# A change to a kernel

A Trainium2 kernel in Tile for eight cores. Each change is traced through the code before it is run; then its result is given, and at the end why.

## The inputs

From the reference program:

~~~python
kernel_name = 'mk_seq_preln_d1_jaxref_r4_1f2186'
~~~

The reference program's inputs, by name, type and shape, before any split over the cores:

~~~text
L0_attn_x: bfloat16 [1, 4096, 512]
L0_attn_A_log: bfloat16 [512, 16]
L0_attn_D: bfloat16 [512]
L0_attn_x_proj_w: bfloat16 [160, 512]
L0_attn_dt_proj_w: bfloat16 [512, 128]
L0_attn_dt_proj_b: bfloat16 [512]
L0_ffn_router_logits: bfloat16 [512, 8]
L0_ffn_gating_einsum: bfloat16 [8, 2, 512, 512]
L0_ffn_linear: bfloat16 [8, 512, 512]
L0_ffn_per_expert_scale: bfloat16 [8]
L0_ffn_router_scale: bfloat16 [512]
~~~

## The kernel

This version passes the check below.

~~~python
import concourse.tile as tile
import concourse.bass as bass
from concourse import mybir
F32 = mybir.dt.float32
BF = mybir.dt.bfloat16
OP = mybir.AluOpType
AF = mybir.ActivationFunctionType
AX = mybir.AxisListType
ET = mybir.EngineType
G = [list(range(8))]
MESH = ("core_a", "core_b", "hbm")
CH = [128, 128, 128, 128]
NC = len(CH)
WARM = 14
BASE = [8 * sum(CH[:c]) for c in range(NC)]
def input_shard_spec():
    return {
        "L0_attn_A_log": (MESH, None),
        "L0_ffn_gating_einsum": (MESH, None, None, None),
    }
def kernel(tc, ins, outs):
    nc = tc.nc
    x = ins["L0_attn_x"]
    out = outs[0]
    pid = nc.sync.partition_id()
    dld = [nc.dram_tensor(f"dld{c}", [64, 8, n], F32) for c, n in enumerate(CH)]
    bcd = [nc.dram_tensor(f"bcd{c}", [32, 8, n], F32) for c, n in enumerate(CH)]
    rud = [nc.dram_tensor(f"rud{c}", [128, 8, n], BF) for c, n in enumerate(CH)]
    yrd = [nc.dram_tensor(f"yrd{c}", [n, 8, 64], F32) for c, n in enumerate(CH[:-1])]
    ogd = [nc.dram_tensor(f"ogd{c}", [n, 8, 512], BF) for c, n in enumerate(CH)]
    with tc.sbuf_pool(name="w", bufs=1) as W, tc.sbuf_pool(name="sc", bufs=2) as A:
        early_cm = tc.sbuf_pool(name="early", bufs=1)
        E = early_cm.__enter__()
        xbs = {}
        wx = E.tile([128, 512], BF, name="wx")
        wbc = E.tile([32, 512], BF, name="wbc")
        wdt = E.tile([128, 4, 128], BF, name="wdt")
        bt = W.tile([8, 2, 64], BF, name="bt")
        gl = E.tile([128, 8, 512], BF, name="gl")
        dbc = W.tile([128, 512], BF, name="dbc")
        alog = E.tile([8, 128], BF, name="alog")
        rw = E.tile([128, 4, 8], BF, name="rw")
        rs = E.tile([4, 128], BF, name="rs")
        pes = W.tile([128, 8], BF, name="pes")
        def ldx(c):
            n = CH[c]
            xbs[c] = A.tile([128, 512], BF, name="xb")
            nc.sync.dma_start(out=xbs[c][0:n], in_=x[0, bass.ds(pid * n + BASE[c], n), :])
        nc.scalar.dma_start(out=wx[:], in_=ins["L0_attn_x_proj_w"][0:128, :])
        nc.scalar.dma_start(out=alog[:], in_=ins["L0_attn_A_log"].rearrange("(j d) n -> j (d n)", j=8))
        nc.scalar.dma_start(out=wdt[:], in_=ins["L0_attn_dt_proj_w"].rearrange("(a p) r -> p a r", p=128))
        ldx(0)
        nc.sync.dma_start(out=wbc[:], in_=ins["L0_attn_x_proj_w"][128:160, :])
        for k in range(2):
            nc.sync.dma_start(out=bt[:, k, :], in_=ins["L0_attn_dt_proj_b"].rearrange("(s d) -> s d", s=8))
        nc.sync.dma_start(out=gl[:], in_=ins["L0_ffn_gating_einsum"][0].rearrange("g (a p) f -> p (g a) f", p=128))
        nc.sync.dma_start(out=dbc[:], in_=ins["L0_attn_D"][:].partition_broadcast(128))
        ldx(1)
        nc.sync.dma_start(out=rw[:], in_=ins["L0_ffn_router_logits"].rearrange("(a p) e -> p a e", p=128))
        nc.sync.dma_start(out=rs[:], in_=ins["L0_ffn_router_scale"].rearrange("(a p) -> a p", p=128))
        nc.sync.dma_start(out=pes[:], in_=ins["L0_ffn_per_expert_scale"][:].partition_broadcast(128))
        nhalf = W.tile([128, 1], F32, name="nhalf")
        idb = W.tile([128, 128], BF, name="idb")
        idf = W.tile([128, 128], F32, name="idf")
        seld = W.tile([128, 8, 128], BF, name="seld")
        idd = W.tile([128, 2, 128], BF, name="idd")
        sel32 = W.tile([128, 4, 32], F32, name="sel32")
        nc.vector.memset(nhalf[:], -0.5)
        kw = dict(allow_small_or_imprecise_dtypes=True)
        it = E.tile([128, 128], F32, name="it")
        it3 = E.tile([128, 8, 8, 16], BF, name="it3")
        it2 = E.tile([128, 2, 2, 64], F32, name="it2")
        it5 = E.tile([128, 4, 32], F32, name="it5")
        t1 = E.tile([128, 1024], BF, name="t1")
        t2 = E.tile([128, 128], F32, name="t2")
        pre = W.tile([128, 1], F32, name="pre")
        def consts1():
            nc.scalar.activation(pre[:], nhalf[:], AF.Softplus)
            nc.gpsimd.iota(it[:], pattern=[[-1, 128]], base=0, channel_multiplier=1, **kw)
            nc.gpsimd.iota(it3[:], pattern=[[-8, 8], [-1, 8], [0, 16]], base=0, channel_multiplier=1, **kw)
            nc.gpsimd.iota(it2[:], pattern=[[-64, 2], [0, 2], [-1, 64]], base=0, channel_multiplier=1, **kw)
            nc.gpsimd.iota(it5[:], pattern=[[128, 4], [-16, 32]], base=0, channel_multiplier=1, **kw)
            nc.vector.tensor_scalar(idf[:], it[:], 0.0, None, OP.is_equal)
            nc.vector.tensor_copy(idb[:], idf[:])
        def consts2():
            i3 = it3[:].rearrange("p a b c -> p (a b c)")
            nc.vector.tensor_scalar(t1[:], i3, 0.0, None, OP.is_equal)
            nc.vector.scalar_tensor_tensor(seld[:].rearrange("p a b -> p (a b)"), i3, 64.0, t1[:], OP.is_equal, OP.add)
            nc.vector.tensor_scalar(idd[:], it2[:].rearrange("p a b c -> p a (b c)"), 0.0, None, OP.is_equal)
            i5 = it5[:].rearrange("p a b -> p (a b)")
            nc.vector.tensor_scalar(t2[:], i5, 0.0, None, OP.is_ge)
            nc.vector.scalar_tensor_tensor(sel32[:].rearrange("p a b -> p (a b)"), i5, 15.0, t2[:], OP.is_le, OP.mult)
        wxT = W.tile([128, 4, 128], BF, name="wxT")
        wbcT = W.tile([128, 4, 32], BF, name="wbcT")
        wdtT = W.tile([128, 8, 2, 64], BF, name="wdtT")
        asc = W.tile([128, 8], F32, name="asc")
        rwf = W.tile([128, 4, 8], F32, name="rwf")
        wg = W.tile([128, 8, 4, 1024], BF, name="wg")
        hlast = W.tile([128, 8], F32, name="hlast")
        rec0 = E.tile([128, 8, 2 * CH[0]], BF, name="rec0")
        yrl = W.tile([128, 8, 64], F32, name="yrl")
        shared = [d[:] for d in dld + bcd + rud + yrd + ogd] + [wg[:].rearrange("p r a h -> p (r a h)"), rec0[:].rearrange("p a b -> p (a b)"), yrl[:].rearrange("p a b -> p (a b)")]
        cc_cm = tc.collective(replica_groups=G, shared_outs=shared, sems=5 * NC + 4)
        cc = cc_cm.__enter__()
        sems = list(cc.sems)
        def exchange(dst, src, **kw):
            sem = sems.pop()
            inc = cc.remote_dma_broadcast_einops(dst, src, remote_sem=sem, **kw)
            cc.wait_inc(sem, inc, acquire=[dst])
        A2A = dict(rearrange="R P S F -> S P R F")
        AG = dict(repeat="R p f -> S p R f")
        with tc.psum_pool(name="qps", bufs=1) as Q:
            def bank(tag, shape, dt=F32):
                return Q.tile(shape, dt, name=tag, bufs=2 if tag == "gp" else 1)
            xds, recus, BCs = {}, {}, {}
            sent = set()
            def prologue(c):
                n = CH[c]
                def ps(shape, dt=F32):
                    return bank("tk", shape, dt)
                st = A.tile([128, 6], F32, name="st")
                mv = A.tile([128, 2], F32, name="mv")
                rstd = A.tile([128, 1], F32, name="rstd")
                xc = xbs[c][0:n]
                nc.vector.bn_stats(st[0:n], xc)
                nc.vector.bn_aggr(mv[0:n], st[0:n])
                nc.vector.tensor_scalar(rstd[0:n], mv[0:n, 1:2], 1e-5, None, OP.add)
                yield
                nc.gpsimd.tensor_tensor(rstd[0:n], rstd[0:n], nhalf[0:n], OP.pow)
                yield
                yield "dve"
                u = A.tile([128, 512], F32, name="u", bufs=1)
                uh = A.tile([128, 512], BF, name="uh", bufs=1)
                ul = A.tile([128, 512], BF, name="ul", bufs=1)
                nc.vector.tensor_scalar(u[0:n], xc, mv[0:n, 0:1], rstd[0:n], OP.subtract, OP.mult)
                yield
                nc.scalar.copy(uh[0:n], u[0:n])
                yield
                uT = A.tile([128, 4, 2, n], BF, name="uT", bufs=1)
                def tr(k, src):
                    tp = ps([128, 4, n], BF)
                    for a in range(4):
                        nc.tensor.transpose(tp[:, a, :], src[0:n, a * 128:(a + 1) * 128], idb[0:n, 0:n])
                    return tp
                yield "tk"
                tp = tr(0, uh)
                yield
                nc.scalar.copy(uT[:, :, 0, :], tp[:])
                rel()
                yield "dve"
                nc.vector.tensor_sub(ul[0:n], u[0:n], uh[0:n])
                yield "tk"
                tp = tr(1, ul)
                yield
                nc.scalar.copy(uT[:, :, 1, :], tp[:])
                rel()
                xd = A.tile([128, 512], F32, name="xd", bufs=3)
                nc.gpsimd.tensor_mul(xd[0:n], u[0:n], dbc[0:n])
                yield
                nc.gpsimd.tensor_add(xd[0:n], xd[0:n], xc)
                xds[c] = xd
                def proj(dst, w):
                    for k in range(2):
                        for a in range(4):
                            nc.tensor.matmul(dst[:], w[:, a, :], uT[:, a, k, :], start=(a + k == 0), stop=(a + k == 4))
                yield "tk"
                ps_r = ps([128, n])
                proj(ps_r, wxT)
                yield
                drh = A.tile([128, n], BF, name="drh", bufs=1)
                drl = A.tile([128, n], BF, name="drl", bufs=1)
                nc.scalar.copy(drh[:], ps_r[:])
                yield "dve"
                nc.vector.tensor_sub(drl[:], ps_r[:], drh[:])
                rel()
                yield "tk"
                ps_b = ps([32, n])
                proj(ps_b, wbcT)
                yield
                paybc = A.tile([32, n], F32, name="paybc", bufs=1)
                nc.scalar.copy(paybc[:], ps_b[:])
                rel()
                yield
                exchange(bcd[c][:], paybc[:], **AG)
                sp = A.tile([128, 8, n], F32, name="sp", bufs=1)
                payu = A.tile([128, 8, n], BF, name="payu", bufs=1)
                for hf in range(2):
                    yield "tk"
                    yield "pre"
                    p = ps([128, 4, n])
                    for i in range(4):
                        s = 4 * hf + i
                        nc.tensor.matmul(p[:, i, :], bt[:].rearrange("p a b -> p (a b)"), idb[0:8, s:s + 1].broadcast_to([8, n]), start=True, stop=False)
                        lw = wdtT[:, s].rearrange("p a b -> p (a b)")
                        nc.tensor.matmul(p[:, i, :], lw, drh[:], start=False, stop=False)
                        nc.tensor.matmul(p[:, i, :], lw, drl[:], start=False, stop=True)
                    yield "exp"
                    nc.scalar.activation(sp[:, 4 * hf:4 * hf + 4, :], p[:], AF.Softplus)
                    rel()
                for hf in range(2):
                    yield "tk"
                    pu = ps([128, 4, n])
                    for i in range(4):
                        s = 4 * hf + i
                        for k in range(2):
                            nc.tensor.matmul(pu[:, i, :], idd[:, s % 2, :], uT[:, s // 2, k, :], start=(k == 0), stop=(k == 1))
                    sl = slice(4 * hf, 4 * hf + 4)
                    yield "dve"
                    nc.vector.tensor_mul(payu[0:64, sl, :], sp[0:64, sl, :], pu[0:64])
                    nc.vector.tensor_mul(sp[64:128, sl, :], sp[64:128, sl, :], pu[64:128])
                    rel()
                    yield
                    nc.scalar.copy(payu[64:128, sl, :], sp[64:128, sl, :])
                    if hf == 0:
                        exchange(dld[c][:], sp[0:64], **A2A)
                for hf in range(2):
                    sl = slice(4 * hf, 4 * hf + 4)
                    yield "dve"
                    nc.vector.tensor_sub(payu[64:128, sl, :], sp[64:128, sl, :], payu[64:128, sl, :])
                yield
                exchange(rud[c][:], payu[:], **A2A)
                sent.add(c)
            def pro01(c, extra):
                n = CH[c]
                t_u0, t_u1, t_r, t_p0, t_p1, t_d0, t_d1, t_b = (
                    ("gp", "gp", "up", "tk", "up", "gp", "gp", "tk") if c == 0 else ("y", "acc", "y", "du", "du", "y", "acc", "y"))
                st = A.tile([128, 6], F32, name="st")
                mv = A.tile([128, 2], F32, name="mv")
                rstd = A.tile([128, 1], F32, name="rstd")
                xc = xbs[c][0:n]
                nc.vector.bn_stats(st[0:n], xc)
                nc.vector.bn_aggr(mv[0:n], st[0:n])
                nc.vector.tensor_scalar(rstd[0:n], mv[0:n, 1:2], 1e-5, None, OP.add)
                yield
                nc.gpsimd.tensor_tensor(rstd[0:n], rstd[0:n], nhalf[0:n], OP.pow)
                yield
                u = A.tile([128, 512], F32, name="u" if c == 0 else "u2", bufs=1)
                uh = A.tile([128, 512], BF, name="uh" if c == 0 else "ob", bufs=1)
                ul = A.tile([128, 512], BF, name="ul" if c == 0 else "u2b", bufs=1 if c == 0 else 2)
                nc.vector.tensor_scalar(u[0:n], xc, mv[0:n, 0:1], rstd[0:n], OP.subtract, OP.mult)
                yield
                nc.scalar.copy(uh[0:n], u[0:n])
                yield
                uT = A.tile([128, 4, 2, n], BF, name="uT" if c == 0 else "yt", bufs=1)
                def tr(tag, src):
                    tp = bank(tag, [128, 4, n], BF)
                    for a in range(4):
                        nc.tensor.transpose(tp[:, a, :], src[0:n, a * 128:(a + 1) * 128], idb[0:n, 0:n])
                    return tp
                tp0 = tr(t_u0, uh)
                nc.vector.tensor_sub(ul[0:n], u[0:n], uh[0:n])
                extra()
                yield
                nc.scalar.copy(uT[:, :, 0, :], tp0[:])
                tp1 = tr(t_u1, ul)
                yield
                nc.vector.tensor_copy(uT[:, :, 1, :], tp1[:])
                yield
                def proj(dst, w):
                    for k in range(2):
                        for a in range(4):
                            nc.tensor.matmul(dst[:], w[:, a, :], uT[:, a, k, :], start=(a + k == 0), stop=(a + k == 4))
                ps_r = bank(t_r, [128, n])
                proj(ps_r, wxT)
                yield
                drh = A.tile([128, n], BF, name="drh", bufs=1) if c == 0 else A.tile([128, n], BF, name="ge")
                drl = A.tile([128, n], BF, name="drl", bufs=1) if c == 0 else A.tile([128, n], BF, name="ub")
                nc.scalar.copy(drh[:], ps_r[:])
                def pum(pu, hf):
                    for i in range(4):
                        s = 4 * hf + i
                        for k in range(2):
                            nc.tensor.matmul(pu[:, i, :], idd[:, s % 2, :], uT[:, s // 2, k, :], start=(k == 0), stop=(k == 1))
                def dt(tag, hf):
                    p = bank(tag, [128, 4, n])
                    for i in range(4):
                        s = 4 * hf + i
                        nc.tensor.matmul(p[:, i, :], bt[:].rearrange("p a b -> p (a b)"), idb[0:8, s:s + 1].broadcast_to([8, n]), start=True, stop=False)
                        lw = wdtT[:, s].rearrange("p a b -> p (a b)")
                        nc.tensor.matmul(p[:, i, :], lw, drh[:], start=False, stop=False)
                        nc.tensor.matmul(p[:, i, :], lw, drl[:], start=False, stop=True)
                    return p
                sl = [slice(0, 4), slice(4, 8)]
                if c == 0:
                    pu = [bank(t_p0, [128, 4, n])[:], None]
                else:
                    pu2 = Q.tile([128, 8, n], F32, name="du")
                    pu = [pu2[:, 0:4, :], pu2[:, 4:8, :]]
                pum(pu[0], 0)
                yield
                nc.vector.tensor_sub(drl[:], ps_r[:], drh[:])
                yield
                d0 = dt(t_d0, 0)
                yield
                sp = A.tile([128, 8, n], F32, name="sp", bufs=1) if c == 0 else A.tile([128, 8, n], F32, name="Y", bufs=3)
                du = A.tile([128, 8, n], F32, name="Y", bufs=3)
                pay = A.tile([128, 8, 2, n], BF, name="X", bufs=5)
                d1 = dt(t_d1, 1)
                nc.scalar.activation(sp[:, sl[0], :], d0[:], AF.Softplus)
                yield
                if c == 0:
                    pu[1] = bank(t_p1, [128, 4, n])[:]
                pum(pu[1], 1)
                nc.vector.tensor_mul(du[:, sl[0], :], sp[:, sl[0], :], pu[0])
                if c == 0:
                    nc.scalar.copy(pay[:, sl[0], 0, :], sp[:, sl[0], :])
                nc.scalar.activation(sp[:, sl[1], :], d1[:], AF.Softplus)
                yield
                nc.scalar.copy(pay[:, sl[0], 1, :], du[:, sl[0], :])
                nc.vector.tensor_mul(du[:, sl[1], :], sp[:, sl[1], :], pu[1])
                if c == 0:
                    nc.gpsimd.tensor_sub(pay[64:128, sl[0], 0, :], sp[64:128, sl[0], :], pay[64:128, sl[0], 0, :])
                    nc.scalar.copy(pay[:, sl[1], 0, :], sp[:, sl[1], :])
                ps_b = bank(t_b, [32, n])
                proj(ps_b, wbcT)
                yield
                nc.scalar.copy(pay[:, sl[1], 1, :], du[:, sl[1], :])
                nc.vector.tensor_sub(pay[64:128, sl[0], 1, :], du[64:128, sl[0], :], pay[64:128, sl[0], 1, :])
                paybc = A.tile([32, n], F32, name="paybc", bufs=1) if c == 0 else A.tile([32, n], F32, name="ac")
                nc.vector.tensor_copy(paybc[:], ps_b[:])
                if c == 0:
                    nc.gpsimd.tensor_sub(pay[64:128, sl[1], 0, :], sp[64:128, sl[1], :], pay[64:128, sl[1], 0, :])
                yield
                nc.vector.tensor_sub(pay[64:128, sl[1], 1, :], du[64:128, sl[1], :], pay[64:128, sl[1], 1, :])
                exchange(bcd[c][:], paybc[:], **AG)
                yield
                if c == 0:
                    exchange(rec0[:], pay[:].rearrange("p s k t -> p s (k t)"), **A2A)
                else:
                    exchange(dld[c][:], sp[0:64], **A2A)
                    exchange(rud[c][:], pay[:, :, 1, :], **A2A)
                sent.add(c)
                yield
                xd = A.tile([128, 512], F32, name="xd", bufs=3)
                nc.gpsimd.tensor_mul(xd[0:n], u[0:n], dbc[0:n])
                nc.gpsimd.tensor_add(xd[0:n], xd[0:n], xc)
                xds[c] = xd
            def ldbc(c):
                T = 8 * CH[c]
                r = []
                if c:
                    recus[c] = A.tile([128, 8, CH[c]], BF, name="recu")
                    nc.sync.dma_start(out=recus[c][:], in_=rud[c][:])
                for k in range(2):
                    t = A.tile([128, T], F32, name="Bq" if k == 0 else "Cq")
                    nc.sync.dma_start(out=t[:], in_=bcd[c][16 * k:16 * k + 16].rearrange("p r t -> p (r t)").unsqueeze(0).broadcast_to([8, 16, T]))
                    r.append(t)
                BCs[c] = r
            sm = {}
            def wprep1():
                tq = Q.tile([128, 2048], BF, name="du")
                sm[0] = tq
                for a in range(4):
                    nc.tensor.transpose(tq[:, a * 128:(a + 1) * 128], wx[:, a * 128:(a + 1) * 128], idb[:])
                for a in range(4):
                    nc.tensor.transpose(tq[:, 512 + a * 128:512 + (a + 1) * 128], wdt[:, a, :], idb[:])
                for a in range(4):
                    nc.tensor.transpose(tq[:, 1024 + a * 32:1024 + (a + 1) * 32], wbc[:, a * 128:(a + 1) * 128], idb[0:32, 0:32])
                nc.tensor.transpose(tq[:, 1152:1160], alog[:], idb[0:8, 0:8])
            rsT = E.tile([128, 4], F32, name="rsT")
            alT = E.tile([128, 8], F32, name="alT")
            def wprep2():
                tq = sm[0]
                nc.scalar.copy(wxT[:].rearrange("p a b -> p (a b)"), tq[:, 0:512])
                for k in range(2):
                    nc.vector.tensor_copy(wdtT[:, :, k, :], tq[:, 512:1024].rearrange("p (s d) -> p s d", s=8))
                nc.vector.tensor_copy(wbcT[:].rearrange("p a b -> p (a b)"), tq[:, 1024:1152])
                nc.vector.tensor_copy(alT[:], tq[:, 1152:1160])
            def wprep3():
                tr_ = bank("tk", [128, 4], BF)
                nc.tensor.transpose(tr_[:], rs[:], idb[0:4, 0:4])
                nc.vector.tensor_scalar(rsT[:], tr_[:], float(512.0 ** -0.5), None, OP.mult)
                nc.scalar.activation(asc[:], alT[:], AF.Exp)
                nc.vector.tensor_scalar(asc[:], asc[:], -1.0, None, OP.mult)
                for a in range(4):
                    nc.vector.tensor_scalar(rwf[:, a, :], rw[:, a, :], rsT[:, a:a + 1], None, OP.mult)
            wgT = E.tile([128, 4, 1024], BF, name="wgT")
            def wgate(a):
                tpu = bank("gp", [128, 1024], BF)
                for m in range(8):
                    nc.tensor.transpose(tpu[:, m * 128:(m + 1) * 128], gl[:, m, a * 128:(a + 1) * 128], idb[:])
                nc.vector.tensor_copy(wgT[:, a, 0:512], tpu[:, 0:512])
                nc.scalar.copy(wgT[:, a, 512:1024], tpu[:, 512:1024])
            def wsend(a):
                exchange(wg[:, :, a, :], wgT[:, a, :], **AG)
            steps = [(c, j) for c in range(NC) for j in range(8)]
            X, Y, DU, DL, yps = {}, {}, {}, {}, {}
            def ld(s):
                if s >= len(steps):
                    return
                c, j = steps[s]
                T = 8 * CH[c]
                X[s] = A.tile([128, T], F32, name="X", bufs=5)
                if c == 0:
                    return
                nc.sync.dma_start(out=X[s][:], in_=dld[c][8 * j:8 * j + 8].rearrange("p r t -> p (r t)").unsqueeze(1).broadcast_to([8, 16, T]))
            def duB(s):
                if s >= len(steps):
                    return
                c, j = steps[s]
                n = CH[c]
                DU[s] = Q.tile([128, 8 * n], F32, name="du")
                if c == 0:
                    DL[s] = []
                    for g in range(2):
                        p = bank("gp", [128, 4 * n])
                        nc.tensor.matmul(p[:], seld[:, j, :], rec0[:, 4 * g:4 * g + 4, 0:n], start=True, stop=True)
                        DL[s].append(p)
                    for g in range(2):
                        nc.tensor.matmul(DU[s][:, g * 4 * n:(g + 1) * 4 * n], seld[:, j, :], rec0[:, 4 * g:4 * g + 4, n:2 * n], start=True, stop=True)
                    for g in range(2):
                        nc.scalar.activation(X[s][:, g * 4 * n:(g + 1) * 4 * n], DL[s][g][:], AF.Exp, scale=asc[:, j:j + 1])
                    return
                for g in range(2):
                    nc.tensor.matmul(DU[s][:, g * 4 * n:(g + 1) * 4 * n], seld[:, j, :], recus[c][:, 4 * g:4 * g + 4, :], start=True, stop=True)
            def ex(s):
                if s >= len(steps):
                    return
                c, j = steps[s]
                if c == 0:
                    return
                nc.scalar.activation(X[s][:], X[s][:], AF.Exp, scale=asc[:, j:j + 1])
            def db(s):
                if s >= len(steps):
                    return
                c, j = steps[s]
                Y[s] = A.tile([128, 8 * CH[c]], F32, name="Y", bufs=3)
                nc.vector.tensor_mul(Y[s][:], DU[s][:], BCs[c][0][:])
            def sc(s):
                c, j = steps[s]
                T = 8 * CH[c]
                nc.vector.tensor_tensor_scan(Y[s][:], X[s][:], Y[s][:], 0.0 if c == 0 else hlast[:, j:j + 1], OP.mult, OP.add)
            def hl(s):
                if s < 0:
                    return
                c, j = steps[s]
                T = 8 * CH[c]
                if c < NC - 1:
                    nc.scalar.copy(hlast[:, j:j + 1], Y[s][:, T - 1:T])
            def pm(s):
                c, j = steps[s]
                nc.gpsimd.tensor_mul(X[s][:], Y[s][:], BCs[c][1][:])
            def ns(s):
                if s < 0:
                    return
                c, j = steps[s]
                n = CH[c]
                if j == 0:
                    yps[c] = Q.tile([128, 2, 2 * n], F32, name="y")
                for g in range(4):
                    nc.tensor.matmul(yps[c][32 * g:32 * g + 32, j // 4, :], sel32[:, j % 4, :], X[s][:, g * 2 * n:(g + 1) * 2 * n],
                                     start=(j % 4 == 0), stop=(j % 4 == 3), tile_position=(0, 32 * g), skip_group_check=True)
            M = {}
            def post(c):
                n = CH[c]
                ysb = A.tile([128, 2, 2 * n], F32, name="u2T", bufs=1)
                nc.scalar.copy(ysb[:], yps[c][:])
                yield "tk"
                yT = bank("tk", [128, 2, 2, 128])
                for jh in range(2):
                    for tb in range(2):
                        nc.tensor.transpose(yT[0:n, jh, tb, :], ysb[:, jh, tb * n:(tb + 1) * n], idf[:])
                yield
                yt = A.tile([128, 8, 64], F32, name="yt", bufs=1)
                for jh in range(2):
                    nc.scalar.copy(yt[0:n, :, jh * 32:(jh + 1) * 32].rearrange("p (g t) c -> p t g c", t=2),
                                   yT[0:n, jh].rearrange("p t (g c) -> p t g c", g=4))
                rel()
                yield
                if c < NC - 1:
                    yr = A.tile([128, 8, 64], F32, name="yr", bufs=1)
                    exchange(yrd[c][:], yt[0:n], **A2A)
                    for _ in range(5):
                        yield
                    nc.sync.dma_start(out=yr[0:n], in_=yrd[c][:])
                    for _ in range(3):
                        yield
                else:
                    yr = yrl
                    exchange(yr[0:n], yt[0:n], **A2A)
                    for _ in range(4):
                        yield
                x1 = A.tile([128, 512], F32, name="x1")
                st = A.tile([128, 6], F32, name="st")
                mv = A.tile([128, 2], F32, name="mv")
                rstd = A.tile([128, 1], F32, name="rstd")
                r2 = A.tile([128, 1], F32, name="r2")
                yield "dve"
                nc.vector.tensor_add(x1[0:n], yr[0:n].rearrange("p a b -> p (a b)"), xds[c][0:n])
                nc.vector.bn_stats(st[0:n], x1[0:n])
                nc.vector.bn_aggr(mv[0:n], st[0:n])
                nc.vector.tensor_scalar(rstd[0:n], mv[0:n, 1:2], 1e-5, None, OP.add)
                yield
                nc.gpsimd.tensor_tensor(rstd[0:n], rstd[0:n], nhalf[0:n], OP.pow)
                yield
                yield "dve"
                u2 = A.tile([128, 512], F32, name="u2", bufs=1)
                nc.vector.tensor_scalar(u2[0:n], x1[0:n], mv[0:n, 0:1], rstd[0:n], OP.subtract, OP.mult)
                nc.vector.tensor_mul(r2[0:n], mv[0:n, 1:2], rstd[0:n])
                nc.vector.tensor_mul(r2[0:n], r2[0:n], rstd[0:n])
                nc.vector.tensor_scalar(r2[0:n], r2[0:n], 1e-6, None, OP.add)
                yield "tk"
                nc.gpsimd.tensor_tensor(r2[0:n], r2[0:n], nhalf[0:n], OP.pow)
                tps = bank("tk", [128, 4, n])
                for a in range(4):
                    nc.tensor.transpose(tps[:, a, :], u2[0:n, a * 128:(a + 1) * 128], idf[0:n, 0:n])
                yield
                u2T = A.tile([128, 4, n], F32, name="u2T", bufs=1)
                u2b = A.tile([128, 4, n], BF, name="u2b")
                nc.scalar.copy(u2T[:], tps[:])
                nc.scalar.copy(u2b[:], tps[:])
                rel()
                yield "tk"
                lps = bank("tk", [128, 8])
                for a in range(4):
                    nc.tensor.matmul(lps[0:n], u2T[:, a, :], rwf[:, a, :], start=(a == 0), stop=(a == 3))
                yield "dve"
                lg = A.tile([128, 16], F32, name="lg")
                mx = A.tile([128, 8], F32, name="mx")
                nm = A.tile([128, 1], F32, name="nm")
                rep = A.tile([128, 16], F32, name="rep")
                exx = A.tile([128, 8], F32, name="exx")
                wt = A.tile([128, 8], F32, name="wt")
                sm = A.tile([128, 1], F32, name="sm")
                nc.vector.memset(lg[0:n, 8:16], -3e38)
                nc.vector.tensor_scalar(lg[0:n, 0:8], lps[0:n], r2[0:n], None, OP.mult)
                rel()
                nc.vector.max(mx[0:n], lg[0:n, 0:8])
                nc.vector.tensor_scalar(nm[0:n], mx[0:n, 0:1], -1.0, None, OP.mult)
                nc.vector.memset(mx[0:n, 2:8], -3e38)
                nc.vector.match_replace(rep[0:n], mx[0:n], lg[0:n], 3e38)
                nc.vector.tensor_tensor(wt[0:n], rep[0:n, 0:8], lg[0:n, 0:8], OP.not_equal)
                yield "exp"
                nc.scalar.activation(exx[0:n], lg[0:n, 0:8], AF.Exp, bias=nm[0:n])
                yield
                yield "dve"
                nc.vector.tensor_mul(wt[0:n], wt[0:n], exx[0:n])
                nc.vector.reduce_sum(sm[0:n], wt[0:n], axis=AX.X)
                nc.vector.reciprocal(sm[0:n], sm[0:n])
                nc.vector.scalar_tensor_tensor(wt[0:n], wt[0:n], sm[0:n], pes[0:n], OP.mult, OP.mult)
                yield "tk"
                wtp = bank("tk", [8, n])
                nc.tensor.transpose(wtp[:], wt[0:n], idf[0:n, 0:n])
                yield
                wT = A.tile([8, n], BF, name="wT", bufs=1)
                nc.scalar.copy(wT[:], wtp[:])
                rel()
                wb = A.tile([128, 8, n], BF, name="wb")
                for hf in range(2):
                    yield "tk"
                    wbp = bank("tk", [128, 4, n])
                    for i in range(4):
                        e = 4 * hf + i
                        nc.tensor.matmul(wbp[:, i, :], idb[0:8, e:e + 1].broadcast_to([8, 128]), wT[:], start=True, stop=True)
                    yield
                    nc.scalar.copy(wb[:, 4 * hf:4 * hf + 4, :], wbp[:])
                    rel()
                    if hf == 0:
                        M[c] = dict(x1=x1, u2b=u2b, wb=wb)
                    experts.extend((c, e) for e in range(4 * hf, 4 * hf + 4))
            experts, GU, ACT_ = [], {}, {}
            def uw(k):
                c, e = k
                m = M[c]
                n = CH[c]
                t = A.tile([128, 4, n], BF, name="u2w", bufs=2)
                nc.gpsimd.tensor_mul(t[:], m["u2b"][:], m["wb"][:, e:e + 1, :].broadcast_to([128, 4, n]))
                m[e] = t
            def gu(k):
                c, e = k
                m = M[c]
                n = CH[c]
                gp = bank("gp", [128, 4, n])
                up = bank("up", [128, 4, n])
                for kk, (dst, src) in enumerate(((gp, m["u2b"]), (up, m[e]))):
                    if kk:
                        point()
                    for h in range(4):
                        for a in range(4):
                            o = kk * 512 + h * 128
                            nc.tensor.matmul(dst[:, h, :], wg[:, e, a, o:o + 128], src[:, a, :], start=(a == 0), stop=(a == 3))
                ub = A.tile([128, 4, n], BF, name="ub")
                nc.scalar.copy(ub[:], up[:])
                GU[k] = (gp, ub)
            def act(k):
                c, e = k
                n = CH[c]
                gp, ub = GU.pop(k)
                ge = A.tile([128, 4, n], BF, name="ge")
                nc.scalar.activation(ge[:], gp[:], AF.Gelu_apprx_tanh)
                ACT_[k] = (ge, ub)
            def mul(k):
                c, e = k
                n = CH[c]
                ge, ub = ACT_.pop(k)
                ac = A.tile([128, 4, n], BF, name="ac")
                nc.vector.tensor_mul(ac[:], ub[:], ge[:])
                ACT_[k] = ac
            def dn(k):
                c, e = k
                n = CH[c]
                ac = ACT_.pop(k)
                if e == 0:
                    M[c]["acc"] = Q.tile([128, 512], F32, name="acc")
                acc = M[c]["acc"]
                for h in range(4):
                    nc.tensor.matmul(acc[0:n], ac[:, h, :], lin[:, e, h, :], start=(e == 0 and h == 0), stop=(e == 7 and h == 3), skip_group_check=True)
                if e == 7:
                    tasks.append(fin(c))
            def fin(c):
                    n = CH[c]
                    acc = M[c]["acc"]
                    ob = A.tile([128, 512], BF, name="ob", bufs=1)
                    nc.vector.tensor_add(ob[0:n], acc[0:n], M[c]["x1"][0:n])
                    yield
                    exchange(ogd[c][:], ob[0:n], **AG)
                    for _ in range(6):
                        yield
                    nc.sync.dma_start(out=out[0, BASE[c]:BASE[c] + 8 * n, :].rearrange("(r p) f -> p r f", p=n), in_=ogd[c][:])
            lock, tasks, want, man_on = [None], [], {}, [False]
            def rel():
                lock[0] = None
            def point(*kinds):
                for t in list(tasks):
                    w = want.get(t)
                    if w == "tk":
                        if lock[0] is not None:
                            continue
                        lock[0] = t
                    elif w is not None and w not in kinds and scanning[0]:
                        continue
                    w = next(t, "end")
                    if w == "end":
                        tasks.remove(t)
                        want.pop(t, None)
                    else:
                        want[t] = w
            def later():
                for c in range(2, NC):
                    yield from prologue(c)
            man = tc.manual_schedule(engines={ET.PE, ET.Activation, ET.DVE, ET.Pool, ET.SP})
            man.__enter__()
            wu = A.tile([128, 512], BF, name="ac")
            nc.vector.memset(wu[:], 0.0)
            consts1()
            wps = bank("up", [128, 512])
            for _ in range(WARM):
                nc.tensor.matmul(wps[:], wu[:, 0:128], wu[:], start=True, stop=True)
            p0 = pro01(0, wprep2)
            p1 = pro01(1, lambda: None)
            next(p0)
            next(p0)
            next(p0)
            wprep1()
            consts2()
            LAG = 4
            for k in range(40):
                a = next(p0, "end")
                if k == 14:
                    ldbc(0)
                    for s in range(3):
                        ld(s)
                b = next(p1, "end") if k >= LAG else None
                if a == "end" and b == "end":
                    break
            wprep3()
            for c in range(2, NC):
                ldx(c)
            scanning = [True]
            ex(0)
            duB(0)
            db(0)
            for a in range(2):
                wgate(a)
                wsend(a)
            NS = len(steps)
            pend, cur = [], []
            for s in range(NS):
                even = s % 2 == 0
                c, j = steps[s]
                if s == 0:
                    tasks.append(later())
                if even:
                    pend, cur = cur, experts[:2]
                    del experts[:2]
                    for k in cur:
                        uw(k)
                    ex(s + 1)
                    if pend:
                        dn(pend[0])
                    point("pre")
                else:
                    if len(cur) > 1:
                        gu(cur[1])
                    point()
                    if cur:
                        act(cur[0])
                duB(s + 1)
                ns(s - 1)
                if j == 0 and c > 0:
                        tasks.insert(0, post(c - 1))
                point()
                sc(s)
                if even and len(pend) > 1:
                    mul(pend[1])
                hl(s - 1)
                pm(s)
                if even:
                    ex(s + 2)
                    point("dve", "exp")
                else:
                    point("dve")
                db(s + 1)
                if even:
                    if cur:
                        gu(cur[0])
                    point()
                else:
                    if len(pend) > 1:
                        dn(pend[1])
                    point()
                    if len(cur) > 1:
                        act(cur[1])
                    if cur:
                        mul(cur[0])
                point("dve")
                if s in (1, 3):
                    wsend(2 + s // 2)
                if s in (0, 2):
                    wgate(2 + s // 2)
                if s == 7:
                    early_cm.__exit__(None, None, None)
                    lin_cm = tc.sbuf_pool(name="lin", bufs=1, reuse_waits="tile")
                    L = lin_cm.__enter__()
                    lin = L.tile([128, 8, 4, 512], BF, name="lin")
                if 7 <= s <= 14:
                    e = s - 7
                    nc.sync.dma_start(out=lin[:, e], in_=ins["L0_ffn_linear"][e].rearrange("(a p) f -> p a f", p=128))
                if j == 4 and c + 1 < NC:
                    assert c + 1 in sent, c
                    ldbc(c + 1)
                ld(s + 3)
            scanning[0] = False
            hl(NS - 1)
            ns(NS - 1)
            tasks.append(post(NC - 1))
            if len(cur) > 1:
                mul(cur[1])
            prev = cur
            while experts or prev or tasks:
                if experts:
                    k = experts.pop(0)
                    if k[1] not in M[k[0]]:
                        uw(k)
                    gu(k)
                    if experts:
                        uw(experts[0])
                    point()
                    act(k)
                    mul(k)
                    prev.append(k)
                    if len(prev) > 1:
                        dn(prev.pop(0))
                elif prev:
                    dn(prev.pop(0))
                point()
            man.__exit__(None, None, None)
            cc_cm.__exit__(None, None, None)
            lin_cm.__exit__(None, None, None)
~~~

## The check

Each version is built for the chip and then run in the instruction-level simulator with its race detector on. The run must end, and the outputs must be finite and agree with the reference within bounds. A version can fail by a data race, a semaphore race, a deadlock, NaN or inf, wrong values, a read of memory that it has not written, or a refusal by the build. The simulator fills memory that was never written with NaN and refuses most reads of bytes that still belong to an earlier tile. Tile gives a tile its slot at its first write; tiles of one tag take their slots in the order in which the code first writes them, while other ready work may be reordered; a deadlock over slots is found when the kernel is built.

## Change 1, to the kernel above

~~~diff
--- before.py
+++ after.py
@@ -35,7 +35,7 @@
         wx = E.tile([128, 512], BF, name="wx")
         wbc = E.tile([32, 512], BF, name="wbc")
         wdt = E.tile([128, 4, 128], BF, name="wdt")
-        bt = W.tile([8, 2, 64], BF, name="bt")
+        bt = W.tile([128, 2, 64], BF, name="bt")
         gl = E.tile([128, 8, 512], BF, name="gl")
         dbc = W.tile([128, 512], BF, name="dbc")
         alog = E.tile([8, 128], BF, name="alog")
@@ -51,8 +51,9 @@
         nc.scalar.dma_start(out=wdt[:], in_=ins["L0_attn_dt_proj_w"].rearrange("(a p) r -> p a r", p=128))
         ldx(0)
         nc.sync.dma_start(out=wbc[:], in_=ins["L0_attn_x_proj_w"][128:160, :])
+        nc.vector.memset(bt[:], 0.0)
         for k in range(2):
-            nc.sync.dma_start(out=bt[:, k, :], in_=ins["L0_attn_dt_proj_b"].rearrange("(s d) -> s d", s=8))
+            nc.sync.dma_start(out=bt[0:8, k, :], in_=ins["L0_attn_dt_proj_b"].rearrange("(s d) -> s d", s=8))
         nc.sync.dma_start(out=gl[:], in_=ins["L0_ffn_gating_einsum"][0].rearrange("g (a p) f -> p (g a) f", p=128))
         nc.sync.dma_start(out=dbc[:], in_=ins["L0_attn_D"][:].partition_broadcast(128))
         ldx(1)
@@ -190,7 +191,7 @@
                     p = ps([128, 4, n])
                     for i in range(4):
                         s = 4 * hf + i
-                        nc.tensor.matmul(p[:, i, :], bt[:].rearrange("p a b -> p (a b)"), idb[0:8, s:s + 1].broadcast_to([8, n]), start=True, stop=False)
+                        nc.tensor.matmul(p[:, i, :], bt[:].rearrange("p a b -> p (a b)"), idb[:, s:s + 1].broadcast_to([128, n]), start=True, stop=False)
                         lw = wdtT[:, s].rearrange("p a b -> p (a b)")
                         nc.tensor.matmul(p[:, i, :], lw, drh[:], start=False, stop=False)
                         nc.tensor.matmul(p[:, i, :], lw, drl[:], start=False, stop=True)
@@ -223,7 +224,7 @@
             def pro01(c, extra):
                 n = CH[c]
                 t_u0, t_u1, t_r, t_p0, t_p1, t_d0, t_d1, t_b = (
-                    ("gp", "gp", "up", "tk", "up", "gp", "gp", "tk") if c == 0 else ("y", "acc", "y", "du", "du", "y", "acc", "y"))
+                    ("y", "acc", "y", "du", "du", "y", "acc", "y") if c == 1 else ("gp", "gp", "up", "tk", "up", "gp", "gp", "tk"))
                 st = A.tile([128, 6], F32, name="st")
                 mv = A.tile([128, 2], F32, name="mv")
                 rstd = A.tile([128, 1], F32, name="rstd")
@@ -234,14 +235,14 @@
                 yield
                 nc.gpsimd.tensor_tensor(rstd[0:n], rstd[0:n], nhalf[0:n], OP.pow)
                 yield
-                u = A.tile([128, 512], F32, name="u" if c == 0 else "u2", bufs=1)
-                uh = A.tile([128, 512], BF, name="uh" if c == 0 else "ob", bufs=1)
-                ul = A.tile([128, 512], BF, name="ul" if c == 0 else "u2b", bufs=1 if c == 0 else 2)
+                u = A.tile([128, 512], F32, name="u2" if c == 1 else "u", bufs=1)
+                uh = A.tile([128, 512], BF, name="ob" if c == 1 else "uh", bufs=1)
+                ul = A.tile([128, 512], BF, name="u2b" if c == 1 else "ul", bufs=2 if c == 1 else 1)
                 nc.vector.tensor_scalar(u[0:n], xc, mv[0:n, 0:1], rstd[0:n], OP.subtract, OP.mult)
                 yield
                 nc.scalar.copy(uh[0:n], u[0:n])
                 yield
-                uT = A.tile([128, 4, 2, n], BF, name="uT" if c == 0 else "yt", bufs=1)
+                uT = A.tile([128, 4, 2, n], BF, name="yt" if c == 1 else "uT", bufs=1)
                 def tr(tag, src):
                     tp = bank(tag, [128, 4, n], BF)
                     for a in range(4):
@@ -249,22 +250,26 @@
                     return tp
                 tp0 = tr(t_u0, uh)
                 nc.vector.tensor_sub(ul[0:n], u[0:n], uh[0:n])
-                extra()
                 yield
                 nc.scalar.copy(uT[:, :, 0, :], tp0[:])
                 tp1 = tr(t_u1, ul)
                 yield
                 nc.vector.tensor_copy(uT[:, :, 1, :], tp1[:])
+                extra()
                 yield
                 def proj(dst, w):
                     for k in range(2):
                         for a in range(4):
                             nc.tensor.matmul(dst[:], w[:, a, :], uT[:, a, k, :], start=(a + k == 0), stop=(a + k == 4))
+                xd = A.tile([128, 512], F32, name="xd", bufs=3)
+                nc.gpsimd.tensor_mul(xd[0:n], u[0:n], dbc[0:n])
+                nc.gpsimd.tensor_add(xd[0:n], xd[0:n], xc)
+                xds[c] = xd
                 ps_r = bank(t_r, [128, n])
                 proj(ps_r, wxT)
                 yield
-                drh = A.tile([128, n], BF, name="drh", bufs=1) if c == 0 else A.tile([128, n], BF, name="ge")
-                drl = A.tile([128, n], BF, name="drl", bufs=1) if c == 0 else A.tile([128, n], BF, name="ub")
+                drh = A.tile([128, n], BF, name="drh", bufs=1) if c != 1 else A.tile([128, n], BF, name="ge")
+                drl = A.tile([128, n], BF, name="drl", bufs=1) if c != 1 else A.tile([128, n], BF, name="ub")
                 nc.scalar.copy(drh[:], ps_r[:])
                 def pum(pu, hf):
                     for i in range(4):
@@ -275,13 +280,13 @@
                     p = bank(tag, [128, 4, n])
                     for i in range(4):
                         s = 4 * hf + i
-                        nc.tensor.matmul(p[:, i, :], bt[:].rearrange("p a b -> p (a b)"), idb[0:8, s:s + 1].broadcast_to([8, n]), start=True, stop=False)
+                        nc.tensor.matmul(p[:, i, :], bt[:].rearrange("p a b -> p (a b)"), idb[:, s:s + 1].broadcast_to([128, n]), start=True, stop=False)
                         lw = wdtT[:, s].rearrange("p a b -> p (a b)")
                         nc.tensor.matmul(p[:, i, :], lw, drh[:], start=False, stop=False)
                         nc.tensor.matmul(p[:, i, :], lw, drl[:], start=False, stop=True)
                     return p
                 sl = [slice(0, 4), slice(4, 8)]
-                if c == 0:
+                if c != 1:
                     pu = [bank(t_p0, [128, 4, n])[:], None]
                 else:
                     pu2 = Q.tile([128, 8, n], F32, name="du")
@@ -292,13 +297,13 @@
                 yield
                 d0 = dt(t_d0, 0)
                 yield
-                sp = A.tile([128, 8, n], F32, name="sp", bufs=1) if c == 0 else A.tile([128, 8, n], F32, name="Y", bufs=3)
+                sp = A.tile([128, 8, n], F32, name="sp", bufs=1) if c != 1 else A.tile([128, 8, n], F32, name="Y", bufs=3)
                 du = A.tile([128, 8, n], F32, name="Y", bufs=3)
                 pay = A.tile([128, 8, 2, n], BF, name="X", bufs=5)
                 d1 = dt(t_d1, 1)
                 nc.scalar.activation(sp[:, sl[0], :], d0[:], AF.Softplus)
                 yield
-                if c == 0:
+                if c != 1:
                     pu[1] = bank(t_p1, [128, 4, n])[:]
                 pum(pu[1], 1)
                 nc.vector.tensor_mul(du[:, sl[0], :], sp[:, sl[0], :], pu[0])
@@ -316,7 +321,7 @@
                 yield
                 nc.scalar.copy(pay[:, sl[1], 1, :], du[:, sl[1], :])
                 nc.vector.tensor_sub(pay[64:128, sl[0], 1, :], du[64:128, sl[0], :], pay[64:128, sl[0], 1, :])
-                paybc = A.tile([32, n], F32, name="paybc", bufs=1) if c == 0 else A.tile([32, n], F32, name="ac")
+                paybc = A.tile([32, n], F32, name="paybc", bufs=1) if c != 1 else A.tile([32, n], F32, name="ac")
                 nc.vector.tensor_copy(paybc[:], ps_b[:])
                 if c == 0:
                     nc.gpsimd.tensor_sub(pay[64:128, sl[1], 0, :], sp[64:128, sl[1], :], pay[64:128, sl[1], 0, :])
@@ -331,10 +336,6 @@
                     exchange(rud[c][:], pay[:, :, 1, :], **A2A)
                 sent.add(c)
                 yield
-                xd = A.tile([128, 512], F32, name="xd", bufs=3)
-                nc.gpsimd.tensor_mul(xd[0:n], u[0:n], dbc[0:n])
-                nc.gpsimd.tensor_add(xd[0:n], xd[0:n], xc)
-                xds[c] = xd
             def ldbc(c):
                 T = 8 * CH[c]
                 r = []
@@ -636,7 +637,7 @@
                     else:
                         want[t] = w
             def later():
-                for c in range(2, NC):
+                for c in range(3, NC):
                     yield from prologue(c)
             man = tc.manual_schedule(engines={ET.PE, ET.Activation, ET.DVE, ET.Pool, ET.SP})
             man.__enter__()
@@ -644,27 +645,32 @@
             nc.vector.memset(wu[:], 0.0)
             consts1()
             wps = bank("up", [128, 512])
-            for _ in range(WARM):
-                nc.tensor.matmul(wps[:], wu[:, 0:128], wu[:], start=True, stop=True)
-            p0 = pro01(0, wprep2)
-            p1 = pro01(1, lambda: None)
-            next(p0)
-            next(p0)
-            next(p0)
+            def warm(k):
+                for _ in range(k):
+                    nc.tensor.matmul(wps[:], wu[:, 0:128], wu[:], start=True, stop=True)
+            def nothing():
+                pass
+            warm(14)
+            ps3 = [pro01(0, wprep2), pro01(1, nothing), pro01(2, nothing)]
+            next(ps3[0])
+            next(ps3[0])
+            next(ps3[0])
             wprep1()
-            consts2()
-            LAG = 4
-            for k in range(40):
-                a = next(p0, "end")
+            LAG = (0, 4, 10)
+            for k in range(60):
+                r = [next(p, "end") if k >= l else None for p, l in zip(ps3, LAG)]
+                if k == 3:
+                    ldx(2)
+                if k == 6:
+                    consts2()
                 if k == 14:
                     ldbc(0)
                     for s in range(3):
                         ld(s)
-                b = next(p1, "end") if k >= LAG else None
-                if a == "end" and b == "end":
+                if r == ["end"] * 3:
                     break
             wprep3()
-            for c in range(2, NC):
+            for c in range(3, NC):
                 ldx(c)
             scanning = [True]
             ex(0)
~~~

### Trace

1. Hunks in order.
 - `bt` grows from 8 to 128 partitions (same 256 bytes per partition), a DVE memset is added, and the two DMAs now write `bt[0:8, k, :]`.
 - Both bias matmuls contract over 128 rows, with `idb[:, s:s+1]` broadcast to `[128, n]`.
 - The tags in `pro01` now test `c == 1`, so chunk 2 takes chunk 0's names: gp, up, tk, u, uh, ul, uT, drh, drl, sp, paybc.
 - `extra()` moves one segment later. The `xd` block moves from the end of `pro01` to just before the `ps_r` projection.
 - `later()` runs `prologue` only for c = 3.
 - The driver runs three `pro01` generators with LAG (0, 4, 10), puts `ldx(2)` at k = 3, moves `consts2()` from before the loop to k = 6, and runs `ldx` for 3 only afterwards.

2. `bt`. The memset writes all 128 rows, then two DMAs overwrite rows 0 to 7. Tile orders this write-after-write pair. Rows 8 to 127 are zero, and `idb` is a complete identity written by `tensor_copy(idb[:], idf[:])` in `consts1()`. Column s is 1 at row s only, so the product is row s of the bias, as before. Both operands start at partition 0 in bf16. Closed by `nc.vector.memset(bt[:], 0.0)`.

3. `extra()`. For chunk 0 this is `wprep2`, which writes wxT, wdtT and wbcT. Count the segments of `pro01(0)`: 1 statistics, 2 pow, 3 u, 4 uh, 5 first transpose, 6 second transpose, 7 uT copy plus `extra()`, 8 `xd` and `proj(ps_r, wxT)`, 9 `drh` and `pum(pu[0], 0)`. Three `next` calls precede the loop, so k = 0 runs segment 4, k = 3 runs segment 7 and k = 4 runs segment 8. `wxT` is written at k = 3 and read at k = 4. Closed for wxT.

4. `consts2()`. Who writes `idd` before its first read? `pum` reads `idd[:, s % 2, :]` in segment 9, which is k = 5. The only write, `nc.vector.tensor_scalar(idd[:], it2[:]...)`, sits in `consts2()`, now called under `if k == 6:` after the list `r` has advanced the generators. So the first read of idd is traced one trip before its first write. In the old code `consts2()` came before the loop. With no earlier write in the code, Tile has no producer for that read to wait on. This is a read-before-write fault. The printed code does not show how the builder treats it. `seld` is first read in `duB(0)`, after the loop, and is not affected.

5. `ldx(2)` at k = 3. Tag xb has two slots, so chunk 2's load waits for chunk 0's last reader. That is the Pool `tensor_add(xd, xd, xc)` traced at k = 4, after the load. Does this close a cycle? The Pool add needs `u` and `dbc`, both from earlier work; `dbc` was loaded on SP ahead of this DMA. SP waits, Pool proceeds. Closed.

6. Tags X and Y. X has 5 slots: pay(0), pay(1), pay(2), then X[0] and onward; the pays are released when their exchanges have read them. Y has 3: du(0), sp(1), du(1), then du(2), which takes du(0)'s slot after its `tensor_sub`. At LAG 10, chunk 2 reaches its `du` segment long after chunk 0's subtractions are issued. No wait points backwards.

7. Tag xd, `bufs=3`. The tiles in order are xd(0), xd(1), xd(2), all written in the loop, then xd(3) from `prologue(3)`. xd(3) needs the slot of xd(0). The last reader of xd(0) is `nc.vector.tensor_add(x1[0:n], yr[0:n]..., xds[c][0:n])` in `post(0)`, inserted at s = 8 (`if j == 0 and c > 0`). When is xd(3) written? Previously `prologue(3)` followed all of `prologue(2)`; now it starts at s = 0.

8. Run `later()` by hand; each step has five points.
 - s = 0: statistics; pow; advance to "dve"; skipped, since `point()` offers no kind; u.
 - s = 1: uh copy; advance to "tk"; lock taken and first transpose; uT copy, then "dve"; `ul` subtraction, then "tk".
 - s = 2: second transpose at `point("pre")`; at the next `point()`, the copy, `rel()` and `nc.gpsimd.tensor_mul(xd[0:n], u[0:n], dbc[0:n])`.

 So the xd(3) write enters the Pool queue at s = 2, before `pm(2)`, whose line is `nc.gpsimd.tensor_mul(X[s][:], Y[s][:], BCs[c][1][:])`.

9. Follow the wait. The xd(3) multiply waits for xd(0)'s release, hence for the x1 add of `post(0)` on DVE. That add needs `yr`, filled from the exchange of `yt`, which comes from `yps[0]`. `yps[0]` is finished by `ns(7)`, whose matmuls read X[7], written by `pm(7)` on Pool. Steps pm(2) to pm(7) stand behind the waiting multiply. Pool is in `manual_schedule(engines={... ET.Pool ...})`, so the traced order is the queue order, and the Trainium skill gives the GPSIMD queue as strict FIFO. The cycle is xd(3) → x1 of post(0) → pm(7) → xd(3). A timing change cannot break it, because only a fourth xd slot or a later start of `prologue(3)` would.

10. Does the old order confirm the difference? `prologue(2)` took many more yields than eight steps offer, and `post(0)` is inserted at the front of `tasks` at s = 8, so the old fourth xd fell around the time xd(0) was retired, with pm(7) already queued. The new start removes that distance.

11. Remaining places. `assert c + 1 in sent` for chunk 2 holds, since `pro01(2)` adds 2 before the steps. Exchanges stay at one bcd, one dld and one rud for chunk 2, so the semaphore count is unchanged. Chunk 2's branch without the `pay[..., 0, :]` writes sends only `pay[:, :, 1, :]`, which is written in full.

12. Weighing. Two faults stand: idd read at k = 5 before its write at k = 6, and the slot cycle on xd from s = 2. The slot cycle holds on every schedule and is found when the kernel is built, before the simulator could see stale or NaN bytes in idd. Whether the idd read tends to a cycle too, the printed code does not show. The forecast is a deadlock at build, with an unwritten read as the alternative.

Verdict before the run: it deadlocks (chance of passing: 3 in 100).

### Result

The version deadlocked.

~~~text
concourse.bass_interp.DeadlockException: Deadlock detected!
Tile xd_699 (needed by I-700, InstTensorTensor from kernel.py::159) is waiting for a slot of tag 'xd' (without tag= or offset=, a tile's tag is its name) of pool 'sc' (bufs=3); all of that tag's slots are held by xd_236, xd_358, xd_466.
If the tiles on a line above must be live at the same time, raise bufs= for their tag or give some of them another tag.
Core 0, ins I-703, InstTensorTensor from kernel.py::443 deadlocked waiting for instruction I-700, InstTensorTensor from kernel.py::159 to start in instruction I-703
Core 0, ins I-704, InstTensorTensor from kernel.py::161 deadlocked waiting for instruction I-700, InstTensorTensor from kernel.py::159 to complete in instruction I-704
Core 0, ins I-704, InstTensorTensor from kernel.py::161 deadlocked waiting for instruction I-703, InstTensorTensor from kernel.py::443 to start in instruction I-704
Core 0, ins I-740, InstMatmult from kernel.py::452 deadlocked waiting for instruction I-703, InstTensorTensor from kernel.py::443 to complete in instruction I-740
Core 0, ins I-741, InstMatmult from kernel.py::452 deadlocked waiting for instruction I-703, InstTensorTensor from kernel.py::443 to complete in instruction I-741
Core 0, ins I-741, InstMatmult from kernel.py::452 deadlocked waiting for instruction I-740, InstMatmult from kernel.py::452 to start in instruction I-741
Core 0, ins I-742, InstMatmult from kernel.py::452 deadlocked waiting for instruction I-741, InstMatmult from kernel.py::452 to start in instruction I-742
Core 0, ins I-743, InstMatmult from kernel.py::452 deadlocked waiting for instruction I-703, InstT
~~~

## Trying a fix

Step 9: `xd_699`, first written by I-700 (line 159), needs a slot held by `xd_236`, `xd_358`, `xd_466`; I-703 (line 443) and `InstMatmult` I-740 wait behind. Chunk 3's `xd` must follow `post(0)`'s x1 add; a fourth buffer looks too large beside `lin`. Step 4's late `consts2()` also needs mending.

~~~diff
--- before.py
+++ after.py
@@ -156,9 +156,5 @@
                 nc.scalar.copy(uT[:, :, 1, :], tp[:])
                 rel()
-                xd = A.tile([128, 512], F32, name="xd", bufs=3)
-                nc.gpsimd.tensor_mul(xd[0:n], u[0:n], dbc[0:n])
-                yield
-                nc.gpsimd.tensor_add(xd[0:n], xd[0:n], xc)
-                xds[c] = xd
+                yield
                 def proj(dst, w):
                     for k in range(2):
@@ -222,4 +218,10 @@
                 exchange(rud[c][:], payu[:], **A2A)
                 sent.add(c)
+                while c - 3 not in M:
+                    yield
+                xd = A.tile([128, 512], F32, name="xd", bufs=3)
+                nc.gpsimd.tensor_mul(xd[0:n], u[0:n], dbc[0:n])
+                nc.gpsimd.tensor_add(xd[0:n], xd[0:n], xc)
+                xds[c] = xd
             def pro01(c, extra):
                 n = CH[c]
@@ -662,5 +664,5 @@
                 if k == 3:
                     ldx(2)
-                if k == 6:
+                if k == 4:
                     consts2()
                 if k == 14:
~~~

`M[0]` is set after `post(0)` has traced its x1 add, so the Pool multiply for chunk 3 waits only on work already queued. `xds[3]` is read after the steps, well after that. `u` and `xb` of chunk 3 live longer, but neither tag has a later tile, so no space is added. `idd` is written at k = 4 and read at k = 5. The remaining risk is a fault in the three-generator interleaving that the deadlock hid. Chance of passing: 84 in 100.

The patched version passed the check.

The run confirms that the two edits together pass; the patched version was not run on a chip. The patch cures the `xd` cycle for the check. The gate on `M` opens later than needed, since `M[0]` is set well after the x1 add, so chunk 3's `xd` gives up its early place. No run tested the `consts2()` hunk alone. Space for a fourth `xd` buffer was not tried.

## Why change 1 failed

Under a manual schedule the first write of a tile waits in its engine's queue for the slot, and everything traced later on that engine waits behind it. The rule comes from the message and from the code, which puts Pool in `manual_schedule`.

Before the change `prologue(2)` ran ahead of `prologue(3)`, and that likely put the fourth `xd` after `post(0)`'s add.

For `idd` the rule is that a tile's first read must be traced after its write.

On a chip. The build stops while the instructions are being ordered, so no program exists and nothing reaches a chip.

The trace in hindsight. The forecast of a deadlock was right. Steps 8 and 9 decided it.

Step 1 is false in one count: `extra()` moves two segments later, not one; it stood in segment 5 and now stands in segment 7, as step 3 lists it.

Step 10's reason is false: "`prologue(2)` took many more yields than eight steps offer". It has 32 yields, and eight steps offer 40 points; its delay came from waits such as "pre", served only at even steps.

Step 9's "only a fourth xd slot or a later start of `prologue(3)` would" is false: the patched version keeps the start and moves only the `xd` block.

Step 4's order stands in the code, read at k = 5 and written at k = 6. The printed part of the message does not name it, and no run had it without the `xd` cycle. Step 12's "tends to a cycle too" is a guess.

To carry over. When a tile's first write into a full tag is traced earlier under a manual schedule, find the step at which it enters the engine queue, and check that the release of at least one of the tag's slots does not need work queued behind that write.
